# A change to a kernel

A Trainium2 kernel in raw Bass. Each change is traced through the code before it is run; then its result is given, and at the end why.

## The inputs

From the reference program:

~~~python
kernel_name = 'mk_conv_preact_d2_conv_nchw384_r2_e15f68'
~~~

The reference program's inputs, by name, type and shape:

~~~text
x: float32 [16, 192, 32, 32]
L0_conv_in_proj_w: float32 [844, 192]
L0_conv_conv_w: float32 [448, 1, 3, 3]
L0_conv_conv_b: float32 [448]
L0_conv_dt_bias: float32 [12]
L0_conv_A_log: float32 [12]
L0_conv_D: float32 [12]
L0_conv_norm_w: float32 [384]
L0_conv_norm_b: float32 [384]
L0_conv_out_proj_w: float32 [192, 384]
L1_conv_W_proj: float32 [416, 192]
L1_conv_b_proj: float32 [416]
L1_conv_A_log: float32 [192, 16]
L1_conv_D: float32 [192]
L1_conv_dt_bias: float32 [192]
L1_conv_W_out: float32 [192, 192]
L1_conv_b_out: float32 [192]
~~~

## The kernel

This version passes the check below. Parts that the changes do not touch are left out, as marked.

~~~python
from contextlib import ExitStack
import concourse.bass as bass
from concourse import mybir
ALU = mybir.AluOpType
ACT = mybir.ActivationFunctionType
F32 = mybir.dt.float32
BF16 = mybir.dt.bfloat16
AX_X = mybir.AxisListType.X
P = 128
B, C, H, W = 16, 192, 32, 32
L = H * W
Q = 128
NCH = L // Q
CB_ = C - P
# ... lines 15 to 17 left out
DI = 384
NS = 32
NH = 12
HD = 32
XM = DI // P
# ... lines 23 to 29 left out
PROJ1 = 2 * C + 2 * S1
DG = P // S1
NDG = C // DG
HALF = L // 2
CPH = HALF // Q
UNITS = 2 * NDG
SLOTS = UNITS
FILLS = 9
FILL_AT = (4, 4, 5, 5, 6, 6, 7, 8, 8)
CONV_AT = 6
TAPS = (6, 6, 6, 6, 6, 6, 5, 3, 4, 4, 4, 3, 4)
CONV_GROUPS = ((0, 0), (1, 0), (3, 0), (2, 0), (0, 1), (1, 1), (2, 1))
SSD_AT = 14
SSD_LAST = 9
# ... lines 44 to 49 stand in the diff
MID = 1
P1_TILES = (("dA", 0), ("xA", 0), ("B", 0), ("C", 0), ("xdB", 0), ("xdB", 1), ("dA", 1), ("xA", 1), ("B", 1), ("C", 1))
# ... lines 52 to 59 stand in the diff
    def at(self, n, k):
        return n * self.per_image + k
class Steps:
    def __init__(self, eng, raised, n):
        self.eng, self.raised, self.n, self.done = eng, raised, n, 0
    def __call__(self, ins):
        self.done += 1
        ins.then_inc(self.raised.sem, 1)
        self.eng.wait_ge(self.raised.sem, self.raised.at(self.n, self.done))
def build(nc, scratch, x_d, inw_d, cw_d, cb_d, dtb_d, alog0_d, d0_d, nw_d, nb_d, outw_d,
          wp_d, bp_d, alog1_d, d1_d, dtb1_d, wo_d, bo_d, out_d):
    with ExitStack() as ctx:
        def sb(name, shape, dt=F32):
            return ctx.enter_context(nc.sbuf_tensor(name, shape, dt))
        def sem(name):
            return ctx.enter_context(nc.semaphore(name))
        def sig(name, per_image):
            return Signal(sem(name), per_image)
# ... lines 78 to 84 stand in the diff
        P1_BANKS = (3, 4, 5, 6, 7, 0, 5, 6, 7, 5)
        ident = sb("ident", [P, P])
        identb = sb("identb", [P, P], BF16)
# ... lines 88 to 94 stand in the diff
        wt0a = sb("wt0a", [P, PROJ0])
        wt0b = sb("wt0b", [CB_, PROJ0])
        wo0 = sb("wo0", [P, XM, C])
        wt1a = sb("wt1a", [P, WCOLS])
        wt1b = sb("wt1b", [CB_ + 2, WCOLS])
# ... lines 100 to 107 stand in the diff
        aneg0 = sb("aneg0", [P, NH])
        dcol = sb("dcol", [P, XM])
        diagd = sb("diagd", [P, XM, P])
        nwc = sb("nwc", [P, XM])
        nbc = sb("nbc", [P, XM])
        aneg1 = sb("aneg1", [P, NDG])
        d1c = sb("d1c", [P, 2])
        boc = sb("boc", [P, 2])
# ... lines 116 to 130 left out
        bcacc = sb("bcacc", [P, HALF])
# ... lines 132 to 145 left out
        cbt = sb("cbt", [P, 2, Q])
        att = sb("att", [P, 2, NH, Q])
        xw = sb("xw", [P, 2, DI])
# ... lines 149 to 155 left out
        yzt = sb("yzt", [P, 2, XM, Q])
        x1a = [sb(f"x1a{p}", [P, L]) for p in range(2)]
        x1b = [sb(f"x1b{p}", [CB_, L]) for p in range(2)]
        xcm = [sb(f"xcm{p}", [P, 3, HALF]) for p in range(2)]
        brep = [sb(f"brep{p}", [P, L]) for p in range(2)]
        crep = [sb(f"crep{p}", [P, L]) for p in range(2)]
        delta = sb("delta", [P, 3, HALF])
# ... lines 163 to 175 stand in the diff
        s_const = sem("constants_made")
        s_pool = sem("pool_constants")
        s_wload = sem("weights_loaded")
        s_wps = sem("weight_transposed")
        s_wev = sem("weight_copied")
        s_prep = sem("weights_prepared")
# ... lines 182 to 228 left out
        p1_copied = sig("p1_copied", 10)
# ... lines 230 to 236 left out
        kept_second = sig("kept_second", 16 * 2)
        delta_read = [sig(f"delta_read{k}", 16 * UNITS // RING) for k in range(RING)]
        u_read = [sig(f"u_read{k}", 16 * UNITS // RING) for k in range(RING)]
        w_made = sig("w_made", UNITS)
        decay_ready = sig("decay_ready", UNITS)
# ... lines 242 to 254 stand in the diff
        dve_mid_steps = sig("dve_mid_steps", DVE_MID_STEPS)
        act_mid_steps = sig("act_mid_steps", ACT_MID_STEPS)
        block = ctx.enter_context(nc.Block())
        def bc(ap, shape):
            return ap.to_broadcast(shape)
        def chunk_at(s, stage):
            c, odd = divmod(s - SSD_AT - stage, 2)
# ... lines 262 to 270 left out
        nat0 = attv[:, 0:7 * C].rearrange("p (r c) -> p r c", c=C)
        nato = attv[:, 7 * C:11 * C].rearrange("p (r c) -> p r c", c=DI)
        natp = attv[:, 11 * C:15 * C].rearrange("p (r c) -> p r c", c=C)
        natw = y0[:, 0, :].rearrange("p (r c) -> p r c", c=C)
# ... lines 275 to 308 left out
        def _(sp):
            n = [0]
            def load(dst, src):
                sp.dma_start(dst, src, allow_slow_non_contiguous=True).then_inc(s_wload, 16)
                n[0] += 1
            def load_x(k):
                sp.dma_start(xa[:, :], x_d[k, 0:P, :]).then_inc(x_loaded.sem, 16)
                sp.dma_start(xb[:, :], x_d[k, P:C, :]).then_inc(x_loaded.sem, 16)
# ... lines 317 to 324 left out
            load(natw[0:CB_, 1, :], wo_d[P:C, :])
# ... lines 326 to 336 left out
            for s in range(S1):
                load(aneg1[s * DG:(s + 1) * DG, :], alog1_d.rearrange("(g d) n -> n d g", d=DG)[s, :, :])
            load(d1c[:, 0:1], d1_d[0:P].rearrange("(p a) -> p a", a=1))
            for h in range(2):
                load(d1c[h * CB_:(h + 1) * CB_, 1:2], d1_d[P:C].rearrange("(p a) -> p a", a=1))
            sp.wait_ge(s_const, 1)
            load(boc[:, 0:1], bo_d[0:P].rearrange("(p a) -> p a", a=1))
            load(boc[0:CB_, 1:2], bo_d[P:C].rearrange("(p a) -> p a", a=1))
            bp = bp_d.rearrange("(a n) -> a n", a=1)
            for d, s0, w in ((0, 0, C), (COL_D, C, P), (COL_DB, C + P, CB_)):
                load(wt1b[CB_:CB_ + 1, d:d + w], bp[:, s0:s0 + w])
            load(bbc[CB_:CB_ + 1, :], bp[:, 2 * C:2 * C + 2 * S1])
# ... lines 349 to 351 left out
            def keep(par, which, src, piece, done):
                if piece == MID:
                    for h in range(2):
                        sp.dma_start(scratch[par, which, P:C, h * HALF:(h + 1) * HALF],
                                     src[h * CB_:(h + 1) * CB_, MID, :]).then_inc(done.sem, 16)
                else:
# ... lines 358 to 364 stand in the diff
                    sp.wait_ge(scanned.sem, scanned.at(b, i - RING + 1))
                for which, (dst, read) in enumerate(((drep, delta_read), (urep, u_read))):
                    if which == 1 and i == P // DG - 1:
                        sp.wait_ge(kept_mid.sem, kept_mid.at(b, 16 * 4))
                    if which == 1 and i == NDG - 1:
                        sp.wait_ge(kept_second.sem, kept_second.at(b, 16 * 2))
                    src = scratch[par, which, g * DG:(g + 1) * DG, hf * HALF:(hf + 1) * HALF]
# ... lines 372 to 379 stand in the diff
                        for at, piece, kept in ((MID_STORE_AT, MID, kept_mid), (LAST_STORE_AT, 2, kept_second)):
                            if s == at:
                                sp.wait_ge(delta_ready.sem, delta_ready.at(b, piece + 1))
                                keep(par, 0, delta, piece, kept)
                                sp.wait_ge(u1_later.sem, u1_later.at(b, piece))
                                keep(par, 1, u1, piece, kept)
                        read_repeated(b, s, par, end)
                    if load_next and s == PRE_AT + RING:
                        sp.wait_ge(x1_ready.sem, x1_ready.at(b + 1, 2 * NCH))
                        load_x(b + 2)
                if first:
                    sp.wait_ge(u1_first.sem, u1_first.at(b + 1, 1))
                    keep(1 - par, 1, u1, 0, kept_first)
                    if scan:
                        sp.wait_ge(scanned.sem, scanned.at(b, UNITS - RING + 1))
# ... lines 395 to 397 left out
            with sp.Fori(0, (B - 4) // 2) as i:
# ... lines 399 to 404 left out
            sp.wait_ge(stored.sem, B * 32)
        @block.gpsimd
        def _(pool):
            done = [0]
            def made_before(ins):
                done[0] += 1
                ins.then_inc(s_pool, 1)
                pool.wait_ge(s_pool, done[0])
            made_before(nc.gpsimd.memset(wt1b[CB_:CB_ + 2, :], 0.0))
            nc.gpsimd.memset(boc[:, :], 0.0).then_inc(s_const, 1)
            pool.wait_ge(s_const, 1)
            made_before(nc.gpsimd.memset(xnb[CB_:CB_ + 2, :], 1.0))
            for t in (ident, identb, maskneg):
                made_before(nc.gpsimd.memset(t[:, :], 0.0))
# ... lines 419 to 424 stand in the diff
            for t in (ident, identb):
                made_before(nc.gpsimd.affine_select(out=t[:, :], in_=t[:, :], compare_op=ALU.not_equal, fill=1.0,
                                                    base=0, pattern=[[-1, P]], channel_multiplier=1))
            made_before(nc.gpsimd.affine_select(out=upper[:, :], in_=upper[:, :], compare_op=ALU.is_ge, fill=0.0,
                                                base=0, pattern=[[1, P]], channel_multiplier=-1))
            made_before(nc.gpsimd.affine_select(out=maskneg[:, :], in_=maskneg[:, :], compare_op=ALU.is_ge,
                                                fill=MASKED, base=0, pattern=[[1, P]], channel_multiplier=-1))
            for t, off in ((ga, 0), (gb, P)):
                v = t[:, :].rearrange("p (q r) -> p q r", r=GROUP)
                made_before(nc.gpsimd.affine_select(out=v, in_=v, compare_op=ALU.is_ge, fill=0.0, base=off,
                                                    pattern=[[-GROUP, 43], [0, GROUP]], channel_multiplier=1))
                made_before(nc.gpsimd.affine_select(out=v, in_=v, compare_op=ALU.is_ge, fill=0.0,
# ... lines 437 to 440 left out
            pool.wait_ge(s_prep, PREPS)
# ... lines 442 to 444 left out
            def scaled_x(n, c):
# ... lines 446 to 450 left out
                nc.gpsimd.tensor_tensor(xw[:, c % 2, :].rearrange("p (h d) -> p h d", d=HD),
                                        xtok[:, c % 2, 0:DI].rearrange("p (h d) -> p h d", d=HD),
                                        bc(wend[:, c, :].unsqueeze(2), [P, NH, HD]), ALU.mult).then_inc(xw_ready.sem, 1)
            def attention(n, c, h0, h1):
# ... lines 455 to 457 left out
                nc.gpsimd.tensor_tensor(a, a, bc(cbt[:, c % 2, :].unsqueeze(1), [P, h1 - h0, Q]),
                                        ALU.mult).then_inc(att_ready.sem, 1)
# ... lines 460 to 479 left out
            def second_half(n, s, par):
                for piece in (MID, 2):
                    if s == piece + 1:
                        pool.wait_ge(delta_ready.sem, delta_ready.at(n, piece + 1))
                        pool.wait_ge(p1_copied.sem, p1_copied.at(n, (K_MID, K_X2)[piece - 1]))
                        nc.gpsimd.tensor_tensor(u1[:, piece, :], delta[:, piece, :], xcm[par][:, piece, :], ALU.mult).then_inc(u1_later.sem, 1)
            def states_by_c(n, i, par, prev):
                hf = i // NDG
                pool.wait_ge(scanned.sem, scanned.at(n, i + 1))
                if i == 0:
                    pool.wait_ge(p1_copied.sem, p1_copied.at(n, K_C))
# ... lines 491 to 497 stand in the diff
                for s in range(SLOTS if scan or first else 2):
                    if s < 2:
                        if end:
                            states_by_c(b - 1, UNITS - 2 + s, 1 - par, False)
                    elif scan:
                        states_by_c(b, s - 2, par, end)
                    if scan:
                        second_half(b, s, par)
                    if first:
# ... lines 507 to 509 left out
        def _(act):
            nc.scalar.preload_act_table_set(EXP_LN)
            for j, (_, n, kn, outs) in enumerate(jobs):
                act.wait_ge(s_wps, j + 1)
                for dst, s, w in outs:
                    src = bank[j % 8][0:kn, s:s + w]
                    if len(dst.shape) == 3:
                        src = bc(src.unsqueeze(2), [kn, w, DG])
                    nc.scalar.copy(dst, src).then_inc(s_wev, 1)
            act.wait_ge(s_wload, 16 * NLOADS)
            for s0, d in ((0, COL_B), (S1, COL_C)):
                nc.scalar.copy(wt1b[CB_:CB_ + 1, d:d + P].rearrange("p (n d) -> p n d", d=DG),
                               bc(bbc[CB_:CB_ + 1, s0:s0 + S1].unsqueeze(2), [1, S1, DG])).then_inc(s_wev, 1)
            nc.scalar.activation(aneg0[:, :], aneg0[:, :], ACT.Exp).then_inc(s_wev, 1)
            nc.scalar.activation(aneg1[:, :], aneg1[:, :], ACT.Exp).then_inc(s_wev, 1)
            act.wait_ge(s_prep, PREPS)
            def copy_fill(n, k):
                ps = bank[FILL_BANKS[k % 3]]
                act.wait_ge(fill_ps.sem, fill_ps.at(n, k + 1))
                if k == 6:
                    ins = nc.scalar.copy(dtx[:, :, :].rearrange("p c h -> p (c h)"), ps[:, 0:NCH * NH])
                elif k == 4:
                    ins = nc.scalar.copy(bcpad[:, 1:17, 1:W + 1], ps[:, :].rearrange("p (r w) -> p r w", w=W))
                elif k == 5:
# ... lines 534 to 540 left out
            def exp_rows(n, c, r):
# ... lines 542 to 546 left out
                for k in range(HPB):
                    h = HPB * r + k
                    ins = nc.scalar.activation(att[:, c % 2, h, :], bank[ROW_BANKS[r]][:, k * Q:(k + 1) * Q], ACT.Exp,
                                               bias=ncs[:, c, h:h + 1])
                ins.then_inc(row_exp.sem, 1)
            def first_block(n, s, step, par, last, again):
# ... lines 553 to 555 left out
                if s == 10:
                    act.wait_ge(dtx_ready.sem, dtx_ready.at(n, 1))
                    step(nc.scalar.activation(dte[:, :, :], dtx[:, :, :], ACT.Abs))
                    nc.scalar.activation(dte[:, :, :], dte[:, :, :], ACT.Exp, scale=-1.0).then_inc(dte_ready.sem, 1)
                    act.wait_ge(dte_ready.sem, dte_ready.at(n, 1))
                    nc.scalar.activation(dtl[:, :, :], dte[:, :, :], ACT.Ln, bias=1.0).then_inc(dtl_ready.sem, 1)
                if s == 12:
                    act.wait_ge(csum_ready.sem, csum_ready.at(n, 1))
                    nc.scalar.activation(lndt[:, :, :], lndt[:, :, :], ACT.Ln).then_inc(lndt_ready.sem, 1)
                    nc.scalar.activation(cexp[:, :, :, :], csum[:, :, :, :], ACT.Exp).then_inc(cexp_ready.sem, 1)
                    nc.scalar.activation(wend[:, :, :], wend[:, :, :], ACT.Exp).then_inc(wexp_ready.sem, 1)
# ... lines 567 to 580 left out
                if c >= 0:
# ... lines 582 to 586 left out
                    nc.scalar.copy(xtok[:, c % 2, :], bank[B_XY][:, 0:DI + NS]).then_inc(xt_copied.sem, 1)
# ... lines 588 to 590 left out
                    nc.scalar.copy(cbt[:, c % 2, :], bank[B_CBT][:, 0:Q]).then_inc(cbt_copied.sem, 1)
# ... lines 592 to 596 left out
            def silu(n, s):
                if s in SILU_AT:
                    half = SILU_AT.index(s)
                    act.wait_ge(conv_done.sem, conv_done.at(n, (4, 7)[half]))
                    for m in range(XM):
                        v = xs[m][:, half * HALF:(half + 1) * HALF]
                        nc.scalar.activation(v, v, ACT.Silu, bias=cb[:, m:m + 1]).then_inc(silu_done.sem, 1)
                    if half == 0:
                        for h in range(2):
                            for k, dst in enumerate((bs, cs_)):
                                r = 64 * h + NS * k
                                nc.scalar.activation(dst[:, h * HALF:(h + 1) * HALF], bcacc[r:r + NS, :], ACT.Silu,
                                                     bias=cb[r:r + NS, XM:XM + 1]).then_inc(silu_done.sem, 1)
                    nc.scalar.preload_act_table_set(EXP_LN)
            def copy_projected(n, k, par, last, again):
                act.wait_ge(p1_ps.sem, p1_ps.at(n, k + 1))
                if k == 0 and last:
# ... lines 614 to 620 stand in the diff
                if what == "xdB":
                    rows_h = slice(h * CB_, (h + 1) * CB_)
                    nc.scalar.copy(xcm[par][rows_h, MID, :], ps[0:CB_, :])
                    nc.scalar.copy(delta[rows_h, MID, :], ps[CB_:P, :]).then_inc(p1_copied.sem, 1)
                else:
                    dst = {"dA": delta[:, PIECE[h], :], "xA": xcm[par][:, PIECE[h], :],
                           "B": brep[par][:, h * HALF:(h + 1) * HALF], "C": crep[par][:, h * HALF:(h + 1) * HALF]}[what]
                    nc.scalar.copy(dst, ps[:, :]).then_inc(p1_copied.sem, 1)
            def softplus_parts(n, h, step):
                cc = slice(h, h + 1)
                act.wait_ge(p1_copied.sem, p1_copied.at(n, (1, K_MID, K_D2)[h]))
                act.wait_ge(y_ps.sem, y_ps.at(n, NCH))
                step(nc.scalar.activation(sp_e[:, cc, :], delta[:, cc, :], ACT.Abs))
                nc.scalar.activation(sp_e[:, cc, :], sp_e[:, cc, :], ACT.Exp, scale=-1.0).then_inc(spe_ready.sem, 1)
                act.wait_ge(spe_ready.sem, spe_ready.at(n, h + 1))
                nc.scalar.activation(sp_l[:, cc, :], sp_e[:, cc, :], ACT.Ln, bias=1.0).then_inc(spl_ready.sem, 1)
            def second_half(n, s, par, step):
                if s == 0:
                    softplus_parts(n, MID, step)
                for k in range(K_MID, K_ALL):
                    if s == k - K_MID:
# ... lines 642 to 682 stand in the diff
                    if first:
                        first_block(b + 1, s, step, 1 - par, scan, end)
                    if scan:
# ... lines 686 to 697 stand in the diff
                    if first:
                        silu(b + 1, s)
                assert not first or step.done == ACT_STEPS, step.done
            passes(act, run)
# ... lines 702 to 714 stand in the diff
            def channel_stats(t, k, n, h):
                return nc.vector.bn_stats(st[0:n, k, h, :], t[:, h * HALF:(h + 1) * HALF])
            def channel_moments():
                nc.vector.memset(spare[:, :], 0.0)
                nc.vector.bn_aggr(mv[:, 0, :], st[:, 0, :, :].rearrange("p a s -> p (a s)")).then_inc(stats_ready.sem, 1)
                nc.vector.bn_aggr(mv[0:CB_, 1, :], st[0:CB_, 1, :, :].rearrange("p a s -> p (a s)")).then_inc(stats_ready.sem, 1)
            def group_deviation(n, g, step):
                dve.wait_ge(gmean_ps.sem, gmean_ps.at(n, g + 1))
                step(nc.vector.tensor_scalar(gm[:, :], bank[3][:, 0:2], 1.0 / GROUP, None, ALU.mult))
                step(nc.vector.tensor_tensor(gd[:, :], mv[:, :, 0], gm[:, :], ALU.subtract))
                step(nc.vector.tensor_tensor(gd[:, :], gd[:, :], gd[:, :], ALU.mult))
                nc.vector.tensor_tensor(gq[:, :], gd[:, :], mv[:, :, 1], ALU.add).then_inc(gdev_ready.sem, 1)
            def group_variance(n, g):
                dve.wait_ge(gvar_ps.sem, gvar_ps.at(n, g + 1))
                nc.vector.tensor_scalar(gv[:, :], bank[4][:, 0:2], 1.0 / GROUP, GEPS, ALU.mult, ALU.add).then_inc(gve_ready.sem, 1)
            def normalise_groups(n, g, ta, tb):
                dve.wait_ge(grstd_ready.sem, grstd_ready.at(n, g + 1))
                nc.vector.tensor_scalar(xna[:, :], ta, gm[:, 0:1], gr[:, 0:1], ALU.subtract, ALU.mult).then_inc(xn_ready.sem, 1)
                nc.vector.tensor_scalar(xnb[0:CB_, :], tb, gm[0:CB_, 1:2], gr[0:CB_, 1:2],
                                        ALU.subtract, ALU.mult).then_inc(xn_ready.sem, 1)
            def conv_tap(n, k, step):
# ... lines 736 to 739 left out
                image, acc = (cpad[m], xs[m][:, h * HALF:(h + 1) * HALF]) if m < XM else (bcpad, bcacc[:, :])
                r0 = h * H // 2 + t // 3
                accv = acc.rearrange("p (r w) -> p r w", w=W)
                win = image[:, r0:r0 + H // 2, t % 3:t % 3 + W]
                if t == 0:
                    ins = nc.vector.tensor_scalar(accv, win, cw[:, m, 0:1], None, ALU.mult)
                else:
                    ins = nc.vector.scalar_tensor_tensor(accv, win, cw[:, m, t:t + 1], accv, ALU.mult, ALU.add)
# ... lines 748 to 756 left out
            def carry_state(n, c, step):
# ... lines 758 to 763 left out
                nc.vector.tensor_tensor(state[:, :], state[:, :], bank[B_STATE][0:NS, 0:DI], ALU.add).then_inc(state_ready.sem, 1)
            def from_state(n, c):
                dve.wait_ge(inter_ps.sem, inter_ps.at(n, c))
                nc.vector.tensor_tensor(yint[:, c % 2, :].rearrange("p (h d) -> p h d", d=HD),
                                        bank[B_STATE][:, 0:DI].rearrange("p (h d) -> p h d", d=HD),
                                        bc(cexp[:, 0, c, :].unsqueeze(2), [P, NH, HD]), ALU.mult).then_inc(yint_ready.sem, 1)
            def chunk_output(n, c, step):
# ... lines 771 to 775 left out
                else:
                    dve.wait_ge(yint_ready.sem, yint_ready.at(n, c))
                    ins = nc.vector.tensor_tensor(y0[:, c % 2, :], yint[:, c % 2, :], bank[B_XY][:, 0:DI], ALU.add)
# ... lines 779 to 783 left out
                nc.vector.tensor_scalar(lve[:, c % 2:c % 2 + 1], lmv[:, c % 2, 1:2], LEPS, None, ALU.add).then_inc(lve_ready.sem, 1)
            def normalise(n, c):
                dve.wait_ge(lrs_ready.sem, lrs_ready.at(n, c + 1))
                nc.vector.tensor_scalar(y0[:, c % 2, :], y0[:, c % 2, :], lmv[:, c % 2, 0:1], lrs[:, c % 2:c % 2 + 1],
                                        ALU.subtract, ALU.mult).then_inc(ynorm_ready.sem, 1)
            def gate(n, c):
# ... lines 790 to 792 left out
                nc.vector.tensor_tensor(yz, yz, bank[B_GATE][:, 0:DI], ALU.mult).then_inc(gated.sem, 1)
            def residual(n, c, par):
                dve.wait_ge(o0_ps.sem, o0_ps.at(n, c + 1))
                t = slice(c * Q, (c + 1) * Q)
                nc.vector.tensor_tensor(x1a[par][:, t], bank[B_OUT][:, 0:Q], xa[:, t], ALU.add).then_inc(x1_ready.sem, 1)
                nc.vector.tensor_tensor(x1b[par][:, t], bank[B_OUT][0:CB_, Q:2 * Q], xb[:, t], ALU.add).then_inc(x1_ready.sem, 1)
            def first_block_soon(n, s, step, par, last, again):
# ... lines 800 to 807 left out
                if s == 9:
                    dve.wait_ge(fill_copied.sem, fill_copied.at(n, 7))
                    nc.vector.tensor_tensor(dtx[:, :, :], dtx[:, :, :], bc(dtb[:, :].unsqueeze(1), [P, NCH, NH]),
                                            ALU.add).then_inc(dtx_ready.sem, 1)
                if s == 11:
                    dve.wait_ge(dtl_ready.sem, dtl_ready.at(n, 1))
                    step(softplus(dtx[:, :, :], dte[:, :, :], dtl[:, :, :], dtu[:, :, :], dt0[:, :, :], step))
                    nc.vector.tensor_tensor(da0[:, :, :], dt0[:, :, :], bc(aneg0[:, :].unsqueeze(1), [P, NCH, NH]),
                                            ALU.mult).then_inc(da_ready.sem, 1)
# ... lines 817 to 822 left out
                if s == 13:
# ... lines 824 to 826 left out
                    nc.vector.tensor_tensor(wend[:, :, :], wend[:, :, :], dt0[:, :, :], ALU.mult).then_inc(wend_ready.sem, 1)
# ... lines 828 to 853 left out
            def first_block_later(n, s, step, par, again):
# ... lines 855 to 865 left out
                if c in (CPH - 1, NCH - 1):
                    h = c // CPH
                    dve.wait_ge(x1_ready.sem, x1_ready.at(n, 2 * (c + 1)))
                    channel_stats(x1a[par], 0, P, h)
                    ins = channel_stats(x1b[par], 1, CB_, h)
# ... lines 871 to 875 left out
                if s == PRE_AT + 7:
                    dve.wait_ge(delta_ready.sem, delta_ready.at(n, 1))
                    dve.wait_ge(p1_copied.sem, p1_copied.at(n, K_XA))
                    nc.vector.tensor_tensor(u1[:, 0, :], delta[:, 0, :], xcm[par][:, 0, :], ALU.mult).then_inc(u1_first.sem, 1)
            def softplus_piece(n, h, step):
                cc = slice(h, h + 1)
# ... lines 882 to 884 left out
            def inputs(b, i, par):
                hf = i // NDG
                if i == 0:
                    dve.wait_ge(p1_copied.sem, p1_copied.at(b, K_B))
                if i == NDG:
                    dve.wait_ge(p1_copied.sem, p1_copied.at(b, 10))
                read = u_read[i % RING]
                dve.wait_ge(read.sem, read.at(b, 16 * (i // RING + 1)))
                w = urep[:, i % RING, :]
                nc.vector.tensor_tensor(w, w, brep[par][:, hf * HALF:(hf + 1) * HALF], ALU.mult).then_inc(w_made.sem, 1)
            def scan_unit(n, i, prev):
                hf, g = i // NDG, i % NDG
                dve.wait_ge(decay_ready.sem, decay_ready.at(n, i + 1))
                dve.wait_ge(w_made.sem, w_made.at(n, i + 1))
                if i >= HRING or prev:
                    dve.wait_ge(hc_ready.sem, hc_ready.at(n, i - HRING + 1))
                    if HRING <= i < NDG + HRING:
# ... lines 902 to 913 stand in the diff
                        if end:
                            scan_unit(b - 1, UNITS - 1, False)
                    elif scan:
                        scan_unit(b, s - 1, end)
                    if scan:
                        inputs(b, s, par)
                        for piece in (MID, 2):
                            if s == piece:
                                softplus_piece(b, piece, mid_step)
                    if first:
                        first_block_later(b + 1, s, step, 1 - par, end)
                assert not first or step.done == DVE_STEPS, step.done
            passes(dve, run)
        @block.tensor
        def _(pe):
            pe.wait_ge(s_const, 2)
            pe.wait_ge(s_wload, 16 * NLOADS)
            for j, (src, n, kn, outs) in enumerate(jobs):
                if j >= 8:
                    pe.wait_ge(s_wev, copies[j - 8])
                nc.tensor.transpose(bank[j % 8][0:kn, 0:n], src, ident[0:n, 0:n]).then_inc(s_wps, 1)
            pe.wait_ge(s_prep, PREPS)
            pe.wait_ge(s_wev, copies[-1] + 2)
            def mm(out, lhsT, rhs, start, stop):
                return nc.tensor.matmul(out, lhsT, rhs, start=start, stop=stop, skip_group_check=True)
            def group_sum(out, stats):
                for m in range(2):
                    mm(out[:, m:m + 1], ga[:, m * P:(m + 1) * P], stats[0], True, False)
                    ins = mm(out[:, m:m + 1], gb[:, m * P:(m + 1) * P], stats[1], False, True)
# ... lines 943 to 974 left out
            def rows(n, c, r):
# ... lines 976 to 980 left out
                mm(ps[:, :].rearrange("p (h q) -> p h q", q=Q), identb[:, :],
                   bc(maskneg[:, :].unsqueeze(1), [P, HPB, Q]), False, True).then_inc(row_ps.sem, 1)
            def transposed_x(n, c):
# ... lines 984 to 990 left out
                nc.tensor.transpose(bank[B_XY][:, DI:DI + NS], bs[:, t], ident[0:NS, 0:NS]).then_inc(xt_ps.sem, 1)
            def b_by_c(n, c):
# ... lines 993 to 997 left out
                mm(bank[B_CBT][:, 0:Q], bs[:, t], cs_[:, t], True, True).then_inc(cb_ps.sem, 1)
            def own_state(n, c):
# ... lines 1000 to 1002 left out
                mm(bank[B_STATE][0:NS, 0:DI], xtok[:, c % 2, DI:DI + NS], xw[:, c % 2, :], True, True).then_inc(state_ps.sem, 1)
            def from_state(n, c):
                pe.wait_ge(state_ready.sem, state_ready.at(n, c))
                mm(bank[B_STATE][:, 0:DI], cs_[:, c * Q:(c + 1) * Q], state[:, :], True, True).then_inc(inter_ps.sem, 1)
# ... lines 1007 to 1047 left out
            def first_block(n, s, again):
                if s == 1:
                    if again is not None:
                        pe.wait_ge(p1_copied.sem, p1_copied.at(n - 1, K_MID))
# ... lines 1052 to 1054 left out
                for k, at in enumerate(FILL_AT):
                    if s == at:
                        if k == 0 and again is not None:
                            pe.wait_ge(p1_copied.sem, p1_copied.at(n - 1, 10))
                        fill(n, k)
                if s == 11:
# ... lines 1061 to 1063 left out
                    mm(bank[B_CSUM][:, 0:w], upper[:, :], da0[:, :, :].rearrange("p c h -> p (c h)"), True, True)
                    mm(bank[B_CSUM][:, w:2 * w], ones[:, :], da0[:, :, :].rearrange("p c h -> p (c h)"), True, True).then_inc(cs_ps.sem, 1)
# ... lines 1066 to 1094 left out
                    group_variances(n, 1)
                for k in range(len(P1_AT)):
                    if s == PRE_AT + P1_AT[k]:
                        if k == 0:
                            pe.wait_ge(xn_ready.sem, xn_ready.at(n, 4))
# ... lines 1100 to 1106 stand in the diff
                o = bank[P1_BANKS[k]]
                c0 = {"xA": 0, "xdB": P, "dA": COL_D, "B": COL_B, "C": COL_C}[what]
                t = slice(h * HALF, (h + 1) * HALF)
                mm(o[:, :], wt1a[:, c0:c0 + P], xna[:, t], True, False)
                mm(o[:, :], wt1b[:, c0:c0 + P], xnb[:, t], False, True).then_inc(p1_ps.sem, 1)
            def second_half(n, s):
                if s == 0:
                    pe.wait_ge(p1_copied.sem, p1_copied.at(n, K_C))
                    project(n, K_D2)
                if s == 1:
                    pe.wait_ge(p1_copied.sem, p1_copied.at(n, K_MID))
                    project(n, K_X2)
# ... lines 1119 to 1181 stand in the diff
                        finish(b, s, 0, par)
                        second_half(b, s)
                    if first:
                        first_block(b + 1, s, end if scan else None)
# ... lines 1186 to 1192 stand in the diff
ACT_MID_STEPS = 2
FILL_TILES = {0: (0, 0), 1: (0, 1), 2: (1, 0), 3: (1, 1), 7: (2, 0), 8: (2, 1)}
SILU_AT = (12, 19)
TINY = 1.1754944e-38
_INS = [("x", (B, C, L)), ("L0_conv_in_proj_w", (PROJ0, C)), ("L0_conv_conv_w", (CONVD, 9)),
        ("L0_conv_conv_b", (CONVD,)), ("L0_conv_dt_bias", (NH,)), ("L0_conv_A_log", (NH,)),
        ("L0_conv_D", (NH,)), ("L0_conv_norm_w", (DI,)), ("L0_conv_norm_b", (DI,)),
        ("L0_conv_out_proj_w", (C, DI)), ("L1_conv_W_proj", (PROJ1, C)), ("L1_conv_b_proj", (PROJ1,)),
        ("L1_conv_A_log", (C, S1)), ("L1_conv_D", (C,)), ("L1_conv_dt_bias", (C,)),
        ("L1_conv_W_out", (C, C)), ("L1_conv_b_out", (C,))]
def kernel(**inputs):
# ... lines 1204 to 1213 left out
    args.append(nc.dram_tensor("out_0_dram", (B, C, L), _mybir.dt.float32, kind="ExternalOutput").ap())
    scratch = nc.dram_tensor("scratch", (2, 2, C, L), _mybir.dt.float32, kind="Internal").ap()
    build(nc, scratch, *args)
    r = _run(nc, [arrays], core_ids=[0])
    return r.results[0]["out_0_dram"].reshape(B, C, H, W)
~~~

## The check

Each version is built for the chip and then run in the instruction-level simulator with its race detector on. The run must end, and the outputs must be finite and agree with the reference within bounds. A version can fail by a data race, a semaphore race, a deadlock, NaN or inf, wrong values, a read of memory that it has not written, or a refusal by the build. The simulator fills memory that was never written with NaN and refuses most reads of bytes that still belong to an earlier tile.

## Change 1, to the kernel above

~~~diff
--- before.py
+++ after.py
@@ -44,6 +44,7 @@
 PRE_AT = SSD_AT + 2 * (NCH - 1) + SSD_LAST
 P1_AT = (4, 4, 5, 6, 8, 9, 10)
 END_AT = (37, 10)
+END_STEPS = 4
 COL_DB, COL_D, COL_B, COL_C = C, 2 * P, 2 * C, 2 * C + P
 WCOLS = 2 * C + 2 * P
 PIECE = (0, 2)
@@ -52,8 +53,19 @@
 K_XA, K_B, K_C, K_MID, K_D2, K_X2 = 2, 3, 4, 6, 7, 8
 K_ALL = len(P1_TILES)
 MID_STORE_AT, LAST_STORE_AT = 6, 8
-RING, HRING, CRING, YQ = 4, 3, 3, 2
-YG = NDG // YQ
+RING, HRING, CRING = 4, 3, 6
+BATCH = 4
+BATCHES = UNITS // BATCH
+HALF_BATCHES = NDG // BATCH
+WIDE_BATCHES = P // DG // BATCH
+SELW = 4 * DG
+def unit(i):
+    p = i % NDG
+    if p < P // DG:
+        strip, q = p % BATCH, p // BATCH
+        return strip * 4 + q, strip, q
+    strip, q = (p - P // DG) % 2, (p - P // DG) // 2
+    return P // DG + strip * 4 + q, strip, q
 class Signal:
     def __init__(self, sem, per_image):
         self.sem, self.per_image = sem, per_image
@@ -78,7 +90,7 @@
         bank = [ctx.enter_context(nc.psum_tensor(f"bank{i}", [P, 512], F32)) for i in range(8)]
         B_GATE, B_OUT, B_YSUM = 0, 1, 2
         B_XY, B_CBT, B_STATE = 3, 4, 5
-        B_YT, B_LAST = (6, 0), (7, 1)
+        B_LAST = ((6, 7), (0, 1))
         FILL_BANKS = (3, 4, 5)
         B_CSUM = 3
         ROW_BANKS = (6, 6, 7)
@@ -88,7 +100,7 @@
         upper = sb("upper", [P, P])
         ones = sb("ones", [P, P])
         maskneg = sb("maskneg", [P, P], BF16)
-        sel = sb("sel", [P, DG])
+        sel = sb("sel", [P, 2 * SELW - DG])
         ga = sb("ga", [P, 43 * GROUP])
         gb = sb("gb", [CB_, 43 * GROUP])
         neghalf = sb("neghalf", [P, 2])
@@ -100,8 +112,8 @@
         bbc = sb("bbc", [CB_ + 1, 2 * S1])
         wo1a = sb("wo1a", [P, C])
         wo1b = sb("wo1b", [P, C])
-        wod1a = sb("wod1a", [P, C])
-        wod1b = sb("wod1b", [P, C])
+        diag1a = sb("diag1a", [P, P])
+        diag1b = sb("diag1b", [P, CB_])
         cw = sb("cw", [P, XM + 1, 9])
         cb = sb("cb", [P, XM + 1])
         dtb = sb("dtb", [P, NH])
@@ -163,13 +175,11 @@
         u1 = sb("u1", [P, 3, HALF])
         drep = sb("drep", [P, RING, HALF])
         urep = sb("urep", [P, RING, HALF])
-        decay = sb("decay", [P, 2, HALF])
         hst = sb("hst", [P, HRING, HALF])
         carry = sb("carry", [P, NDG])
         hc = sb("hc", [P, CRING, HALF])
-        y1 = sb("y1", [P, NCH, C])
-        y1ta = xw[:, 0, 0:2 * Q].rearrange("p (k q) -> p k q", q=Q)
-        y1tb = xw[:, 1, 0:2 * Q].rearrange("p (k q) -> p k q", q=Q)
+        y1a = sb("y1a", [P, HALF])
+        y1b = sb("y1b", [P, HALF])
         attv = att[:, :, :, :].rearrange("p a h q -> p (a h q)")
         sp_e = attv[:, 0:3 * HALF].rearrange("p (c d) -> p c d", d=HALF)
         sp_l = attv[:, 3 * HALF:6 * HALF].rearrange("p (c d) -> p c d", d=HALF)
@@ -242,13 +252,11 @@
         scanned = sig("scanned", UNITS)
         carried = sig("carried", NDG)
         hc_ready = sig("hc_ready", UNITS)
-        y_sum_ps = sig("y_sum_ps", UNITS)
-        y1_copied = sig("y1_copied", 2 * YQ)
-        y1t_ps = sig("y1t_ps", NCH)
-        y1t_copied = sig("y1t_copied", NCH)
-        x1_ps = sig("x1_ps", NCH)
-        o1_ps = sig("o1_ps", NCH)
-        out_ready = sig("out_ready", NCH)
+        y_sum_ps = sig("y_sum_ps", BATCHES)
+        y1_copied = sig("y1_copied", 4)
+        x1_ps = sig("x1_ps", 4)
+        o1_ps = sig("o1_ps", 4)
+        out_ready = sig("out_ready", 4)
         stored = sig("stored", 32)
         dve_steps = sig("dve_steps", DVE_STEPS)
         act_steps = sig("act_steps", ACT_STEPS)
@@ -358,7 +366,7 @@
                     h = piece // 2
                     sp.dma_start(scratch[par, which, 0:P, h * HALF:(h + 1) * HALF], src[:, piece, :]).then_inc(done.sem, 16)
             def read_repeated(b, i, par, prev):
-                hf, g = i // NDG, i % NDG
+                hf, g = i // NDG, unit(i)[0]
                 if i == 0:
                     sp.wait_ge(kept_first.sem, kept_first.at(b, 16 * 2))
                 elif i >= RING or prev:
@@ -372,8 +380,8 @@
                     sp.dma_start(dst[:, i % RING, :], bc(src.unsqueeze(0), [S1, DG, HALF])).then_inc(read[i % RING].sem, 16)
             def traffic(b, par, scan, end, first, load_next):
                 for s in range(SLOTS):
-                    if end and s == END_AT[1] + CPH + RING + 1:
-                        sp.wait_ge(out_ready.sem, out_ready.at(b - 1, NCH))
+                    if end and s == END_AT[1] + END_STEPS + RING + 1:
+                        sp.wait_ge(out_ready.sem, out_ready.at(b - 1, 4))
                         sp.dma_start(out_d[b - 1, 0:P, :], x1a[1 - par][:, :]).then_inc(stored.sem, 16)
                         sp.dma_start(out_d[b - 1, P:C, :], x1b[1 - par][:, :]).then_inc(stored.sem, 16)
                     if scan:
@@ -419,6 +427,7 @@
             for t in (upper, ones, ga, gb):
                 made_before(nc.gpsimd.memset(t[:, :], 1.0))
             made_before(nc.gpsimd.memset(neghalf[:, :], -0.5))
+            made_before(nc.gpsimd.memset(sel[:, :], 0.0))
             made_before(nc.gpsimd.memset(mv[:, :, :], 0.0))
             for t in cpad + [bcpad]:
                 made_before(nc.gpsimd.memset(t[:, :, :], 0.0))
@@ -491,7 +500,7 @@
                 if i == NDG:
                     pool.wait_ge(p1_copied.sem, p1_copied.at(n, 10))
                 if i >= CRING or prev:
-                    pool.wait_ge(y_sum_ps.sem, y_sum_ps.at(n, i - CRING + 1))
+                    pool.wait_ge(y_sum_ps.sem, y_sum_ps.at(n, (i - CRING) // BATCH + 1))
                 nc.gpsimd.tensor_tensor(hc[:, i % CRING, :], hst[:, i % HRING, :], crep[par][:, hf * HALF:(hf + 1) * HALF],
                                         ALU.mult).then_inc(hc_ready.sem, 1)
             def run(b, par, scan, end, first):
@@ -614,7 +623,7 @@
                     act.wait_ge(kept_mid.sem, kept_mid.at(n - 1, 16 * 4))
                     act.wait_ge(kept_second.sem, kept_second.at(n - 1, 16 * 2))
                 if k == 0 and again:
-                    act.wait_ge(y1t_copied.sem, y1t_copied.at(n - 2, NCH))
+                    act.wait_ge(y_sum_ps.sem, y_sum_ps.at(n - 2, BATCHES))
                     act.wait_ge(hc_ready.sem, hc_ready.at(n - 2, UNITS))
                 what, h = P1_TILES[k]
                 ps = bank[P1_BANKS[k]]
@@ -642,41 +651,33 @@
                         copy_projected(n, k, par, False, False)
                 if s == 1:
                     softplus_parts(n, 2, step)
-            def copy_y(n, q, prev):
-                hf, k = q // YQ, q % YQ
-                act.wait_ge(y_sum_ps.sem, y_sum_ps.at(n, YG * (q + 1)))
-                if q == 0 and prev:
-                    act.wait_ge(y1t_ps.sem, y1t_ps.at(n - 1, NCH))
-                nc.scalar.copy(y1[:, CPH * hf:CPH * (hf + 1), k * YG * DG:(k + 1) * YG * DG],
-                               bank[B_YSUM][:, 0:CPH * YG * DG].rearrange("p (c d) -> p c d", d=YG * DG)).then_inc(y1_copied.sem, 1)
+            def copy_wide(n, hf):
+                act.wait_ge(y_sum_ps.sem, y_sum_ps.at(n, HALF_BATCHES * hf + WIDE_BATCHES))
+                nc.scalar.copy(y1a[:, :], bank[B_YSUM][:, :]).then_inc(y1_copied.sem, 1)
+            def copy_rest(n, hf):
+                r = slice(hf * CB_, (hf + 1) * CB_)
+                act.wait_ge(y_sum_ps.sem, y_sum_ps.at(n, HALF_BATCHES * (hf + 1)))
+                nc.scalar.copy(y1b[r, :], bank[B_YSUM][r, :]).then_inc(y1_copied.sem, 1)
             def finish(n, s, h, par):
                 j = s - END_AT[h]
-                r = slice(h * CB_, (h + 1) * CB_)
-                if 0 <= j < CPH:
-                    k = CPH * h + j
-                    act.wait_ge(y1t_ps.sem, y1t_ps.at(n, k + 1))
-                    if k >= 2:
-                        act.wait_ge(o1_ps.sem, o1_ps.at(n, k - 1))
-                    nc.scalar.copy(y1ta[:, k % 2, :], bank[B_YT[h]][:, 0:Q])
-                    nc.scalar.copy(y1tb[r, k % 2, :], bank[B_YT[h]][r, Q:2 * Q]).then_inc(y1t_copied.sem, 1)
-                if 1 <= j <= CPH:
-                    k = CPH * h + j - 1
-                    act.wait_ge(o1_ps.sem, o1_ps.at(n, k + 1))
-                    t = slice(k * Q, (k + 1) * Q)
-                    nc.scalar.activation(x1a[par][:, t], bank[B_LAST[h]][:, 0:Q], ACT.Identity, bias=boc[:, 0:1])
-                    nc.scalar.activation(x1b[par][:, t], bank[B_LAST[h]][0:CB_, Q:2 * Q], ACT.Identity,
+                t = slice(h * HALF, (h + 1) * HALF)
+                if j == 1:
+                    act.wait_ge(o1_ps.sem, o1_ps.at(n, 2 * h + 1))
+                    nc.scalar.activation(x1a[par][:, t], bank[B_LAST[h][0]][:, :], ACT.Identity,
+                                         bias=boc[:, 0:1]).then_inc(out_ready.sem, 1)
+                if j == 3:
+                    act.wait_ge(o1_ps.sem, o1_ps.at(n, 2 * h + 2))
+                    nc.scalar.activation(x1b[par][:, t], bank[B_LAST[h][1]][0:CB_, :], ACT.Identity,
                                          bias=boc[0:CB_, 1:2]).then_inc(out_ready.sem, 1)
             def run(b, par, scan, end, first):
                 step = Steps(act, act_steps, b + 1)
                 mid_step = Steps(act, act_mid_steps, b)
-                for s in range(SLOTS if scan or first else END_AT[1] + CPH + 1):
+                for s in range(SLOTS if scan or first else END_AT[1] + END_STEPS):
                     if scan:
                         read = delta_read[s % RING]
                         act.wait_ge(read.sem, read.at(b, 16 * (s // RING + 1)))
-                        if s >= 2 or end:
-                            act.wait_ge(scanned.sem, scanned.at(b, s - 1))
-                        g = s % NDG
-                        nc.scalar.activation(decay[:, s % 2, :], drep[:, s % RING, :], ACT.Exp,
+                        g = unit(s)[0]
+                        nc.scalar.activation(drep[:, s % RING, :], drep[:, s % RING, :], ACT.Exp,
                                              scale=aneg1[:, g:g + 1]).then_inc(decay_ready.sem, 1)
                     if scan:
                         second_half(b, s, par, mid_step)
@@ -686,12 +687,14 @@
                         if 2 <= s < NDG + 2:
                             act.wait_ge(scanned.sem, scanned.at(b, s - 1))
                             nc.scalar.copy(carry[:, s - 2:s - 1], hst[:, (s - 2) % HRING, HALF - 1:HALF]).then_inc(carried.sem, 1)
-                        for q in range(2 * YQ - 1):
-                            if s == YG * (q + 1) + 2:
-                                copy_y(b, q, end)
+                        for hf in range(2):
+                            if s == hf * NDG + BATCH * WIDE_BATCHES + 2:
+                                copy_wide(b, hf)
+                        if s == NDG + 2:
+                            copy_rest(b, 0)
                     if end:
                         if s == 2:
-                            copy_y(b - 1, 2 * YQ - 1, False)
+                            copy_rest(b - 1, 1)
                         finish(b - 1, s, 1, 1 - par)
                     if scan:
                         finish(b, s, 0, par)
@@ -702,13 +705,15 @@
         @block.vector
         def _(dve):
             dve.wait_ge(s_const, 2)
-            nc.vector.tensor_reduce(sel[:, :], ident[:, :].rearrange("p (n d) -> p d n", d=DG), AX_X, ALU.add).then_inc(s_prep, 1)
+            nc.vector.tensor_reduce(sel[:, SELW - DG:SELW], ident[:, :].rearrange("p (n d) -> p d n", d=DG), AX_X, ALU.add).then_inc(s_prep, 1)
             dve.wait_ge(s_wload, 16 * NLOADS)
             for m in range(XM):
                 nc.vector.tensor_scalar(diagd[:, m, :], ident[:, :], dcol[:, m:m + 1], None, ALU.mult).then_inc(s_prep, 1)
             dve.wait_ge(s_wev, copies[-1] + 4)
-            nc.vector.tensor_scalar(wod1a[:, :], wo1a[:, :], d1c[:, 0:1], None, ALU.mult).then_inc(s_prep, 1)
-            nc.vector.tensor_scalar(wod1b[:, :], wo1b[:, :], d1c[:, 1:2], None, ALU.mult).then_inc(s_prep, 1)
+            nc.vector.tensor_scalar(diag1a[:, :], ident[:, :], d1c[:, 0:1], None, ALU.mult).then_inc(s_prep, 1)
+            for h in range(2):
+                r = slice(h * CB_, (h + 1) * CB_)
+                nc.vector.tensor_scalar(diag1b[r, :], ident[r, r], d1c[r, 1:2], None, ALU.mult).then_inc(s_prep, 1)
             nc.vector.tensor_scalar(aneg0[:, :], aneg0[:, :], -1.0, None, ALU.mult).then_inc(s_prep, 1)
             nc.vector.tensor_scalar(aneg1[:, :], aneg1[:, :], -1.0, None, ALU.mult).then_inc(s_prep, 1)
             dve.wait_ge(s_prep, PREPS)
@@ -902,12 +907,12 @@
                         dve.wait_ge(carried.sem, carried.at(n, i - HRING + 1))
                 if hf:
                     dve.wait_ge(carried.sem, carried.at(n, g + 1))
-                nc.vector.tensor_tensor_scan(hst[:, i % HRING, :], decay[:, i % 2, :], urep[:, i % RING, :],
+                nc.vector.tensor_tensor_scan(hst[:, i % HRING, :], drep[:, i % RING, :], urep[:, i % RING, :],
                                              carry[:, g:g + 1] if hf else 0.0, ALU.mult, ALU.add).then_inc(scanned.sem, 1)
             def run(b, par, scan, end, first):
                 step = Steps(dve, dve_steps, b + 1)
                 mid_step = Steps(dve, dve_mid_steps, b)
-                for s in range(SLOTS if scan or first else END_AT[1] + CPH + 1):
+                for s in range(SLOTS if scan or first else END_AT[1] + END_STEPS):
                     if first:
                         first_block_soon(b + 1, s, step, 1 - par, scan, end)
                     if s == 0:
@@ -1100,7 +1105,7 @@
                         if k == K_MID:
                             pe.wait_ge(p1_copied.sem, p1_copied.at(n, K_B))
                         if k == 3 and again is not None:
-                            pe.wait_ge(out_ready.sem, out_ready.at(n - 1, CPH))
+                            pe.wait_ge(out_ready.sem, out_ready.at(n - 1, 2))
                         project(n, k)
             def project(n, k):
                 what, h = P1_TILES[k]
@@ -1119,63 +1124,58 @@
                 if s == 2:
                     pe.wait_ge(p1_copied.sem, p1_copied.at(n, K_D2))
                     project(n, K_X2 + 1)
-            def sum_states(n, i, prev):
-                g = i % YG
-                if g == 0:
-                    q = i // YG
-                    if q:
-                        pe.wait_ge(y1_copied.sem, y1_copied.at(n, q))
-                    elif prev:
-                        pe.wait_ge(y1_copied.sem, y1_copied.at(n - 1, 2 * YQ))
-                pe.wait_ge(hc_ready.sem, hc_ready.at(n, i + 1))
-                for c in range(CPH):
-                    o = c * YG * DG + g * DG
-                    ins = mm(bank[B_YSUM][:, o:o + DG], hc[:, i % CRING, c * Q:(c + 1) * Q], sel[:, :], True, True)
+            def sum_states(n, k, par, prev):
+                hf, kk = k // HALF_BATCHES, k % HALF_BATCHES
+                r = slice(hf * CB_, (hf + 1) * CB_)
+                if kk in (0, WIDE_BATCHES):
+                    done = 2 * hf + (kk > 0)
+                    if done or prev:
+                        pe.wait_ge(y1_copied.sem, y1_copied.at(n, done))
+                if kk == 0:
+                    pe.wait_ge(p1_copied.sem, p1_copied.at(n, (K_XA, K_X2 + 1)[hf]))
+                if kk == WIDE_BATCHES:
+                    pe.wait_ge(p1_copied.sem, p1_copied.at(n, (K_MID - 1, K_MID)[hf]))
+                pe.wait_ge(hc_ready.sem, hc_ready.at(n, BATCH * (k + 1)))
+                for i in range(BATCH * k, BATCH * (k + 1)):
+                    _, strip, q = unit(i)
+                    r0 = 32 * strip if kk < WIDE_BATCHES else hf * CB_ + 32 * strip
+                    ins = mm(bank[B_YSUM][r0:r0 + 32, :], sel[:, SELW - DG - DG * q:2 * SELW - DG - DG * q],
+                             hc[:, i % CRING, :], q == 0, False)
+                if kk == WIDE_BATCHES - 1:
+                    ins = mm(bank[B_YSUM][:, :], diag1a[:, :], xcm[par][:, PIECE[hf], :], False, True)
+                if kk == HALF_BATCHES - 1:
+                    ins = mm(bank[B_YSUM][r, :], diag1b[r, :], xcm[par][r, MID, :], False, True)
                 ins.then_inc(y_sum_ps.sem, 1)
             def finish(n, s, h, par):
                 j = s - END_AT[h]
+                if not 0 <= j < END_STEPS:
+                    return
                 r = slice(h * CB_, (h + 1) * CB_)
-                if 0 <= j < CPH:
-                    k = CPH * h + j
-                    if j == 0:
-                        pe.wait_ge(y1_copied.sem, y1_copied.at(n, YQ * (h + 1)))
-                    if k >= 1:
-                        pe.wait_ge(y1t_copied.sem, y1t_copied.at(n, k))
-                    nc.tensor.transpose(bank[B_YT[h]][:, 0:P], y1[:, k, 0:P], ident[:, :])
-                    mm(bank[B_YT[h]][r, Q:2 * Q], y1[:, k, P:C], ident[:, :], True, True).then_inc(y1t_ps.sem, 1)
-                if 1 <= j <= CPH:
-                    k = CPH * h + j - 1
-                    pe.wait_ge(y1t_copied.sem, y1t_copied.at(n, k + 1))
-                    if k >= 1:
-                        pe.wait_ge(out_ready.sem, out_ready.at(n, k))
-                    t = slice((j - 1) * Q, j * Q)
-                    tt = slice(k * Q, (k + 1) * Q)
-                    tiles = [(bank[B_LAST[h]][0:w, m * Q:(m + 1) * Q], slice(m * P, m * P + w)) for m, w in enumerate((P, CB_))]
-                    for (o, c), x1 in zip(tiles, (x1a, x1b)):
-                        w = c.stop - c.start
-                        ins = mm(o, ident[0:w, 0:w], x1[par][:, tt], w == P, False)
-                    ins.then_inc(x1_ps.sem, 1)
-                    for o, c in tiles:
-                        mm(o, wod1a[:, c], xcm[par][:, PIECE[h], t], False, False)
-                        mm(o, wo1a[:, c], y1ta[:, k % 2, :], False, False)
-                    pe.wait_ge(x1_ps.sem, x1_ps.at(n, k + 1))
-                    for o, c in tiles:
-                        mm(o, wod1b[r, c], xcm[par][r, MID, t], False, False)
-                        ins = mm(o, wo1b[r, c], y1tb[r, k % 2, :], False, True)
-                    ins.then_inc(o1_ps.sem, 1)
+                t = slice(h * HALF, (h + 1) * HALF)
+                m, late = divmod(j, 2)
+                w, x1 = (P, CB_)[m], (x1a, x1b)[m]
+                c = slice(m * P, m * P + w)
+                o = bank[B_LAST[h][m]][0:w, :]
+                if not late:
+                    mm(o, ident[0:w, 0:w], x1[par][:, t], True, False).then_inc(x1_ps.sem, 1)
+                else:
+                    pe.wait_ge(x1_ps.sem, x1_ps.at(n, 2 * h + m + 1))
+                    pe.wait_ge(y1_copied.sem, y1_copied.at(n, 2 * (h + 1)))
+                    mm(o, wo1a[:, c], y1a[:, :], False, False)
+                    mm(o, wo1b[r, c], y1b[r, :], False, True).then_inc(o1_ps.sem, 1)
             def run(b, par, scan, end, first):
-                for s in range(SLOTS if scan or first else END_AT[1] + CPH + 1):
-                    if s < 3:
+                for s in range(SLOTS if scan or first else END_AT[1] + END_STEPS):
+                    if s == 2:
                         if end:
-                            sum_states(b - 1, UNITS - 3 + s, False)
-                    elif scan:
-                        sum_states(b, s - 3, end)
+                            sum_states(b - 1, BATCHES - 1, 1 - par, False)
+                    elif scan and s > 2 and (s - 2) % BATCH == 0:
+                        sum_states(b, (s - 2) // BATCH - 1, par, end)
                     if end:
                         if scan and s == END_AT[1]:
                             pe.wait_ge(p1_copied.sem, p1_copied.at(b, 10))
                         finish(b - 1, s, 1, 1 - par)
                         if s == SSD_AT + 5:
-                            pe.wait_ge(out_ready.sem, out_ready.at(b - 1, NCH))
+                            pe.wait_ge(out_ready.sem, out_ready.at(b - 1, 4))
                     if scan:
                         if first and s == END_AT[0]:
                             pe.wait_ge(row_exp.sem, row_exp.at(b + 1, NRB * NCH))
@@ -1186,7 +1186,7 @@
             passes(pe, run)
 EXP_LN = "natural_log_exp_and_others"
 NLOADS = 57
-PREPS = 8
+PREPS = 9
 DVE_STEPS = 95
 ACT_STEPS = 2
 DVE_MID_STEPS = 6
~~~

### Trace

1. The hunks, in order.
- Constants: `END_STEPS = 4`, `CRING` 3→6, `BATCH = 4`, `unit()`; YQ and YG go.
- Banks: `B_LAST = ((6, 7), (0, 1))`; B_YT goes.
- SBUF: `sel` widened; wod1a/b→`diag1a/b`; `decay`, `y1`, y1ta/y1tb go; `y1a/y1b` come.
- Signals: `y_sum_ps` per BATCHES, four others with 4 per image, y1t pair removed.
- SP: g through `unit`, store slot and count.
- Pool: sel memset, batched `y_sum_ps` wait.
- Act: wait before tile 0, `copy_wide`/`copy_rest`, `finish`, in-place Exp on `drep`, one `scanned` wait removed.
- DVE: sel reduce into a slice, diagonals, scan reads `drep`.
- PE: batched sums, new `finish`, waits for `out_ready` 2 and 4. PREPS 9.

2. Shapes. S1 is in a left-out line. Slot 47 (PRE_AT 37 + 10) must exist and the strips must be 32 rows, which fits S1=16: DG=8, NDG=24, UNITS=48, HALF_BATCHES=6, WIDE_BATCHES=4, BATCHES=12, SELW=32. SBUF changes by +192−768−4096+6144−6144+4096 = −576 bytes, so space is no issue.

3. `unit`. Positions 0..15 give strip p%4, q p//4, g=4·strip+q: each of 0..15 once. Positions 16..23 give strips 0,1 and q 0..3: g 16..23 once. SP and Act both use `unit(..)[0]`, so data and `aneg1` column agree. `carry` is indexed by position, the same in both halves. Positions 0..15 remain channels below 128, so the `kept_mid` wait at i=15 still precedes the first middle read at i=16, and `kept_second` at i=23 precedes i=24.

4. `sel` is [128,56], reduced into columns 24:32. For q the slice is 24−8q : 56−8q, always 32 wide; the ones land in output columns 8q..8q+7. q=3 gives 0:32, q=0 gives 24:56, both in bounds. The other columns are zero from the Pool memset. DVE writes after `s_const` 2; that second increment is in a left-out line, but ident, made later by Pool, is read behind the same wait.

5. Accumulation in bank 2. Could start on one strip clear another? Batch 0 holds q=0 on strips at rows 0, 32, 64, 96: four quadrants. The Trainium skill's PSUM page states that the clear covers bank × written quadrants, so they are independent. Batches 1..3 add q=1..3, then `diag1a` adds D·x over all rows. Batch 4 has q 0,0,1,1 on rows hf*64+0/32; batch 5 has 2,2,3,3, then `diag1b[r]`. Row 32·strip+8q+d is the right channel, and D·x before Wo equals the old scaled-weight product.

6. Row tiles. `diag1b[r]` has K=64 at row 64 for hf=1, after K=128 matmuls to bank 2. Those span all rows, so they are not a disjoint row tile. The two K=64 tiles (rows 0 and 64) are apart by `y1_copied` waits. In `finish`, `ident[0:64]` and `wo1b[64:128]` on bank 1 are separated by the `x1_ps` wait. The operand starts used here are legal, with 32 and 96 only for the 32-row strips, and N=512 fills one bank.

7. `y1_copied`: Act copies at slots 18, 26, 42 and 2 of the next pass, counts 1..4. PE waits 1 at batch 4 (slot 22), 2 at batch 6 (30), 3 at batch 10 (46), and `at(n, 0)` at batch 0, meaning all four of the previous image. No bank 2 read overlaps a write. y1a is read by PE at slots 38 and 40, rewritten at 42; Act at slot 40 waited for `o1_ps` 2. For h=1 it is read at 11 and 13, rewritten at 18 after `o1_ps` 4. y1b uses disjoint halves; rows 0:63 are rewritten at slot 26, later than the slot 13 wait.

8. hc ring, 6 slots; 48%6=0. Unit i overwrites i−6, in batch (i−6)//4. i=6 waits 1; i=10 waits 2; i=47 waits 11. With prev, i=0 waits at(n,−1): 11 old batches done, and unit 42 is in batch 10; i=2 waits at(n,0), unit 44 in batch 11. Deadlock? Unit 4k+3 needs batch k−1 only, so batch k can fill. Batch k runs at PE slot 4k+6 and its last unit at Pool slot 4k+5; batch 11 runs at slot 2 after Pool slots 0 and 1. The chain advances.

9. In-place Exp. SP refills drep slot i%4 after `scanned` of unit i−4; i=0 is covered by the `UNITS - RING + 1` wait at the pass end. Act waits `delta_read`, DVE waits `decay_ready`. The removed Act wait also ordered Act after DVE's reading of sp_e/sp_l, which alias att. At Act slot 14, `delta_read` of unit 14 implies `scanned` 11, past DVE's slot 2 `softplus_piece`. That ordering survives. The carry copy keeps its own wait.

10. xcm. Wide reads wait 2 and 9 tile copies; xA1 is the eighth. The rest waits 5 and 6, matching xdB 0 and 1. Reuse two images later waits `y_sum_ps.at(n - 2, BATCHES)`, the end of all xcm reads, since `finish` no longer reads xcm.

11. `finish`. h=0: banks 6,7 at slots 37..40 behind `row_exp`; project 3 on bank 6 (slot 43) waits `out_ready` 2, raised at 38 and 40. h=1: banks 0,1 at slots 10..13 behind `p1_copied` 10; slot 19 waits `out_ready` 4, as does SP before the store. Each output activation follows `o1_ps`, after the PE read of the same x1 half. In the last pass range(14) reaches j=3.

12. PREPS: 1+3+1+2+2 = 9. `diag1b[r]` takes ident, d1c and output all from row 64 for h=1, and d1c is loaded in both halves. xw no longer aliases y1t; left-out scaled_x waits cannot be checked and are not held against the version.

13. Weighing. No fault follows from the printed lines. The riskiest new access is PE's whole-batch read of hc against Pool's rewrite, closed by `(i - CRING) // BATCH + 1`; next is bank 2 reuse, closed by `y1_copied.at(n, done)`. The forecast is a pass.

Verdict before the run: it passes the check (chance of passing: 84 in 100).

### Result

The version passed the check. It also gave the right result on a Trainium2 chip.

## Why change 1 passed

A near version failed with a data race:

~~~text
RaceCondition: Single-core race (core 0)
WRITE(hc) without proper synchronization with prior op READ(hc) which is PE instruction #8788, but this WRITE is only synchronized with PE instructions through #8785.
Prior Instruction I-12522 :  PE Matmult wait:S[hc_ready]>=720 out=[dt.float32@bank2_set+32768:[[512, 32], [1, 512]]] in=[dt.float32@hc_set+1024:[[3584, 128], [1, 512]], dt.float32@sel_set+8:[[56, 128], [1, 32]]] start_tensor_calc=False stop_tensor_calc=False tile_size=(128, 32) tile_position=(0, 64) 
[cut]
~~~

From that version to this one:

~~~diff
--- before.py
+++ after.py
@@ -54,5 +54,5 @@
 K_ALL = len(P1_TILES)
 MID_STORE_AT, LAST_STORE_AT = 6, 8
-RING, HRING, CRING = 4, 3, 7
+RING, HRING, CRING = 4, 3, 6
 BATCH = 4
 BATCHES = UNITS // BATCH
~~~

The riskiest place is Pool's rewrite of an `hc` slot that PE still reads for the previous image. Pool waits for `y_sum_ps.at(n, (i - CRING) // BATCH + 1)`. That names the slot's last reader as unit `i - CRING`, which holds across images only if `CRING` divides `UNITS` = 48. With `CRING` = 6 it does: unit 2 reuses slot 2 of unit 44, and its wait is (2-6)//4+1 = 0, so all 12 earlier batches are done.

The near version has `CRING` = 7, and 48 % 7 = 6. Unit 2 still replaces unit 44 (44 % 7 = 2), but the wait becomes (2-7)//4+1 = -1. That covers 11 batches, units 0 to 43, while unit 44 is in batch 11.

The message fits. `hc_set+1024` with a row of 3584 = 7·512 is slot 2. `hc_ready>=720` is 15·48, the last batch of image 14. `sel_set+8` is q = 2, and tile position (0, 64) is strip 0 of the second half: unit 44. The write is then likely unit 2 of image 15, synchronized only through #8785 while the read is #8788.

The deciding rule, that the wait must cover the slot's real last reader, comes from the code; the message confirms it.

The trace in hindsight. Step 8 decided it. It records 48 % 6 = 0 and recounts as right: waits 1, 2 and 11 for units 6, 10 and 47, then -1 for unit 0 and 0 for unit 2 against units 42 and 44.

Step 2 inferred S1 = 16. Step 4 rested on the left-out second `s_const` increment and step 12 on left-out `scaled_x` waits. Step 9 rested partly on left-out uses of `att`. The pass under the race detector settles these doubts for the simulator, and the correct run on a chip agrees.

To carry over. When a change resizes a ring whose slot is `i % CRING` and whose wait uses `i - CRING` across images, check that the ring size divides the units per image. Otherwise recompute the slot's last reader for the first units of the next image.
